# A change to a kernel

A Trainium2 kernel in raw Bass. Each change is traced through the code before it is run; then its result is given, and at the end why.

## The inputs

From the reference program:

~~~python
kernel_name = 'mk_sandwich_d2_jaxref_r8_db4dc8'
~~~

The reference program's inputs, by name, type and shape:

~~~text
L0_attn_x: float32 [8, 512, 128]
L0_attn_wq: float32 [1024, 128]
L0_attn_bq: float32 [1024]
L0_attn_wk: float32 [1024, 128]
L0_attn_bk: float32 [1024]
L0_attn_wv: float32 [1024, 128]
L0_attn_bv: float32 [1024]
L0_attn_wo: float32 [128, 1024]
L0_attn_bo: float32 [128]
L0_ffn_gate_w: float32 [64, 128]
L0_ffn_gate_bias: float32 [64]
L0_ffn_eg_w: float32 [64, 64, 128]
L0_ffn_eu_w: float32 [64, 64, 128]
L0_ffn_ed_w: float32 [64, 128, 64]
L0_ffn_sg_w: float32 [128, 128]
L0_ffn_su_w: float32 [128, 128]
L0_ffn_sd_w: float32 [128, 128]
L1_attn_W_in: float32 [512, 128]
L1_attn_conv_w: float32 [256, 1, 4]
L1_attn_conv_b: float32 [256]
L1_attn_W_xproj: float32 [33, 256]
L1_attn_W_dt: float32 [256, 1]
L1_attn_b_dt: float32 [256]
L1_attn_A_log: float32 [256, 16]
L1_attn_D: float32 [256]
L1_attn_W_out: float32 [128, 256]
L1_ffn_Ws1: float32 [128, 64]
L1_ffn_Ws2: float32 [64, 128]
L1_ffn_W1: float32 [8, 128, 64]
L1_ffn_W2: float32 [8, 64, 128]
L1_ffn_Wr: float32 [128, 8]
~~~

## The kernel

This version passes the check below. Parts that the changes do not touch are left out, as marked.

~~~python
from contextlib import ExitStack
import concourse.bass as bass
from concourse import mybir
F32 = mybir.dt.float32
F32R = mybir.dt.float32r
ALU = mybir.AluOpType
ACT = mybir.ActivationFunctionType
AX = mybir.AxisListType
P = 128
NB = 8
S = 512
NT = S // P
D = 128
H = 16
DK = 64
NP = H // 2
E, G, TG, TK = 64, 8, 4, 6
NHID = 8
WUCH = 8
NJ = 1 + E // 2
DI, DS, DC = 256, 16, 4
NI = DI // P
E2 = 8
NJ2 = 1 + E2 // 2
# ... lines 25 to 27 left out
TAKEN = -3e38
# ... lines 29 to 34 left out
SMALL, NSMALL = columns([
    ("cos", S), ("sin", S), ("bqk", NP * 4), ("bv", NP), ("bo", 1),
    ("gbias", E), ("convw", NI * DC), ("convb", NI), ("wx", NI * 64), ("wdt", NI), ("bdt", NI),
    ("alog", NI * DS), ("dskip", NI), ("wout", NI * D)])
ONCE, NONCE = columns([("eye", P), ("mask", P), ("sel", 1024), ("pick", 33), ("gate", E), ("wr", E2)])
PART_OFF = [0, 512, 1024, 896]
PROB_OFF = [0, 128, 384, 768]
def layers_kernel(nc, x_in, small_in, once_in, wqk_in, wv_in, wo_in, wg_in, wu_in, wd_in, win_in, w1_in, w2_in, out):
    ctx = ExitStack()
    with ctx:
        def sb(name, shape, dt=F32):
            return ctx.enter_context(nc.sbuf_tensor(name, shape, dt))
        small = sb("small", [P, NSMALL])
        def sm(name):
            a, b = SMALL[name]
            return small[:, a:b]
        wv_h, wv_l = sb("wv_h", [P, H * DK], F32R), sb("wv_l", [P, H * DK], F32R)
        wo_h, wo_l = sb("wo_h", [P, NP, D], F32R), sb("wo_l", [P, NP, D], F32R)
        wg_h = sb("wg_h", [P, NJ * P], F32R)
        wu_h = sb("wu_h", [P, NJ * P], F32R)
        win_h, win_l = sb("win_h", [P, 2 * DI], F32R), sb("win_l", [P, 2 * DI], F32R)
        w1_h, w1_l = sb("w1_h", [P, NJ2 * P], F32R), sb("w1_l", [P, NJ2 * P], F32R)
        w2 = sb("w2", [P, NJ2, D])
        gate_h, gate_l = sb("gate_h", [P, E], F32R), sb("gate_l", [P, E], F32R)
        wr_h, wr_l = sb("wr_h", [P, E2], F32R), sb("wr_l", [P, E2], F32R)
        ident_r, mask_r = sb("ident_r", [P, P], F32R), sb("mask_r", [P, P], F32R)
        pick_r = sb("pick_r", [P, 33], F32R)
        sel_r = sb("sel_r", [P, 1024], F32R)
        negA = sb("negA", [P, NI * DS])
        half_neg = sb("half_neg", [P, NT])
        ident = ident_r[:, :].bitcast(F32)
        x0, xA, xB = (sb(n, [P, NT, D]) for n in ("x0", "xA", "xB"))
        class Lane:
            def __init__(lane, n, bank):
                lane.name, lane.bank = n, bank
                lane.xn = sb("xn_" + n, [P, NT, D])
                lane.yT = lane.xn[:, :, :].rearrange("p a b -> p (a b)")
                lane.xT_h, lane.xT_l = sb("xT_h_" + n, [P, S], F32R), sb("xT_l_" + n, [P, S], F32R)
                lane.stats, lane.mv = sb("stats_" + n, [P, NT, 6]), sb("mv_" + n, [P, NT, 2])
                lane.ve, lane.rstd = sb("ve_" + n, [P, NT]), sb("rstd_" + n, [P, NT])
        bk = [ctx.enter_context(nc.psum_tensor(f"bank{i}", [P, S], F32)) for i in range(8)]
# ... lines 76 to 78 left out
                  ("B", F32): sb("work_b", [P, WORKB]), ("B", F32R): sb("workr_b", [P, WORKBR], F32R)}
        sizes = {("A", F32): WORK, ("A", F32R): WORKR, ("B", F32): WORKB, ("B", F32R): WORKBR}
        at = {k: 0 for k in spaces}
        def piece(*dims, dt=F32, lane="A"):
            n = 1
            for d in dims:
                n *= d
            k = (lane, dt)
            assert at[k] + n <= sizes[k], (k, at[k], n)
            a = spaces[k][:, at[k]:at[k] + n]
            at[k] += n
            if len(dims) == 2:
                a = a.rearrange("p (a b) -> p a b", b=dims[1])
            if len(dims) == 3:
                a = a.rearrange("p (a b c) -> p a b c", b=dims[1], c=dims[2])
            return a
        def again(lane, f32=0, f32r=0):
            at[(lane, F32)], at[(lane, F32R)] = f32, f32r
        v = piece(NT, H * DK)
        wqk = piece(2, 2, 4 * P, dt=F32R)
        ropeA, ropeB = piece(S), piece(S)
        q_rot, k_rot = piece(2, S), piece(2, S)
        prob = piece(2, 1280)
        probT = piece(2, 1280)
        o_h, o_l = piece(S, dt=F32R), piece(S, dt=F32R)
        nmax, rsum, rinv = piece(8), piece(8), piece(8)
        again("A", 0, 2 * 2 * 4 * P)
        wd = piece(NJ, D)
        wg_l = piece(NJ * P, dt=F32R)
        wu_l = spaces[("A", F32R)][:, 0:2 * WUCH * P].rearrange("p (a b) -> p a b", b=WUCH * P)
        sg = piece(2, S)
        su = piece(S)
        hid = piece(NHID, S)
        sc = piece(NT, E)
        gm, gr = piece(NT, G + 4), piece(NT, G + 4)
        g8 = piece(NT, 8)
        gmask = piece(NT, G)
        ms, sr = piece(NT, E + 2), piece(NT, E + 2)
        s8 = piece(NT, 8)
        csum = piece(NT)
        comb = piece(NT, E)
        cs = piece(NT, P)
        combT = piece(S, dt=F32R)
        xin = piece(NI, S + DC - 1, lane="B")
        ca, cb, u, sz, xs, delta, du, dBu, Cs = (piece(NI, S, lane="B") for _ in range(9))
        y1 = laneB.yT
        bc_r = piece(S, dt=F32R, lane="B")
        Bs = spaces[("B", F32)][:, 0:NI * S].rearrange("p (a b) -> p a b", b=S)
        dA, hc, hs = xs, ca, cb
        again("B")
        r2, rp2, h2 = (piece(2, S, lane="B") for _ in range(3))
        lg = piece(NT, E2, lane="B")
        v8 = piece(NT, 8, lane="B")
        e2, gate2 = piece(NT, lane="B"), piece(NT, lane="B")
# ... lines 133 to 141 stand in the diff
        wqk_split = nc.dram_tensor("wqk_split", (NP, P, 2, 4 * P), F32, kind="Internal").ap()
# ... lines 143 to 228 stand in the diff
        names = """x_in_ wv_in x_out out_done pow_ask pow_done xn_ready_a xn_turned_a xT_h_done_a xT_l_done_a y_copied_a y_turned_a
            xn_ready_b xn_turned_b xT_h_done_b xT_l_done_b y_copied_b y_turned_b
            dve_seq act_seq wqk0 wqk1 wg_low_in wu_low_in wd_in_ v_made v_kept proj_made rope_terms rope_sum
            s_made max_done exp_done rinv_done norm_done pt_made pt_kept pv_made o_h_done o_l_done wo_made
            x0_used lg_made lg_exp comb_turned comb_ask combT_done g_made u_made silu_done u_kept act1_done c_made hid_done down_made
            xz_made xin_done sz_done conv_done u_done xp_made bc_done dt_made xs_done sp_exp sp_w1 sp_ln delta_done
            spread_made spread_kept dA_done dBu_done scan_done hc_done y_made y1_done y2_done out_made
            l2_made l2_exp l2_ask p2_ask p2_turned pT2_done up2_made relu_done p2_made h2_done down2_made""".split()
        sem = {n: ctx.enter_context(nc.semaphore(n)) for n in names}
        first, last_sem = sem[names[0]], sem[names[-1]]
        NU = NI * DS
        SLOTS = 3 * H
        SPREAD, DECAY, SCAN, READ, SUM = 7, 8, 9, 10, 11
        LC, LD = 6, 7
        B0 = 6
        NEXT = 31
        B_POWER, B_POWER2 = 0, B0 + 23
        WCH = 11
        def turn(A, B, out_dst, x_src=None, x_next=None):
            def rope_bank(n):
                return bk[(2, 3, 4, 1)[n]] if n < 4 else bk[4]
            def value_bank(n):
                return bk[(0, 6, 2, 3)[n % 4]]
            def score_bank(n, qb):
                return bk[(3 * n + (0, 0, 1, 2)[qb]) % 2], P if qb == 1 else 0
            with nc.Block() as block:
                @block.sync
                def _(sp):
                    if A:
                        if x_src is not None:
                            sp.dma_start(x0[:, :, :], x_src.rearrange("o (t p) d -> (o p) t d", p=P)).then_inc(sem["x_in_"], 16)
                        for p in range(NP):
                            if p >= 2:
                                sp.wait_ge(sem["proj_made"], 4 * (p - 1))
                            sp.dma_start(wqk[:, p % 2, :, :].bitcast(F32), wqk_split[p]).then_inc(sem[f"wqk{p % 2}"], 16)
                        def load_wu(c):
                            w = slice(c * WUCH * P, min((c + 1) * WUCH, NJ) * P)
                            if c >= 2:
# ... lines 267 to 272 stand in the diff
                        for c in range(NJ // WCH):
                            w = slice(c * WCH * P, (c + 1) * WCH * P)
                            sp.dma_start(wg_l[:, w].bitcast(F32), wg_low[:, w]).then_inc(sem["wg_low_in"], 16)
                            sp.wait_ge(sem["wg_low_in"], 16 * (c + 1))
                            sp.dma_start(wd[:, c * WCH:(c + 1) * WCH, :].rearrange(flat), wd_in[:, w]).then_inc(sem["wd_in_"], 16)
                            sp.wait_ge(sem["wd_in_"], 16 * (c + 1))
                            if c == 0:
                                sp.wait_ge(sem["wu_low_in"], 16)
                                load_wu(1)
                                if x_next is not None:
                                    if x_src is not None:
                                        sp.wait_ge(sem["x_in_"], 16)
                                    sp.wait_ge(sem["x0_used"], 1)
                                    sp.dma_start(x0[:, :, :], x_next.rearrange("o (t p) d -> (o p) t d", p=P)).then_inc(sem["x_in_"], 16)
                        for c in range(2, -(-NJ // WUCH)):
                            sp.wait_ge(sem["wu_low_in"], 16 * c)
                            load_wu(c)
                    if B:
                        sp.wait_ge(sem["x_out"], 1)
                        sp.dma_start(out_dst.rearrange("o (t p) d -> (o p) t d", p=P), xB[:, :, :]).then_inc(sem["out_done"], 16)
                        sp.wait_ge(sem["out_done"], 16)
                @block.tensor
                def _(pe):
# ... lines 296 to 300 left out
                    def turn_xn(L, k):
                        if L is laneA and x_src is None:
# ... lines 303 to 317 left out
                    def xz(i):
# ... lines 319 to 322 left out
                        c = slice(i * P, (i + 1) * P)
                        mm3(bk[(7, 5)[i % NI]][:, :], win_h[:, c], win_l[:, c], laneB.xT_h[:, :], laneB.xT_l[:, :])\
                            .then_inc(sem["xz_made"], 1)
                    def xproj():
                        wx = sm("wx").rearrange("p (i n) -> p i n", n=64)
# ... lines 328 to 332 left out
                    def spread_row(row):
                        return mm(bk[5][:, :], pick_r[:, row:row + 1].broadcast_to([P, P]), bc_r[:, :], start=True, stop=True)
# ... lines 335 to 358 left out
                    def out_proj():
                        pe.wait_ge(sem["y2_done"], NI)
                        wout = sm("wout").rearrange("p (i n) -> p i n", n=D)
# ... lines 362 to 364 left out
                    def logits2():
                        wait_xT(laneB, 1)
                        for t in range(NT):
                            tt = slice(t * P, (t + 1) * P)
                            last = mm3(bk[5][:, t * E2:(t + 1) * E2], laneB.xT_h[:, tt], laneB.xT_l[:, tt], wr_h[:, :], wr_l[:, :])
# ... lines 370 to 375 left out
                    def up2(j):
                        c = slice(j * P, (j + 1) * P)
# ... lines 378 to 381 left out
                        mm3(bk[3][:, :], w1_h[:, c], w1_l[:, c], laneB.xT_h[:, :], laneB.xT_l[:, :]).then_inc(sem["up2_made"], 1)
                        if j:
# ... lines 384 to 386 left out
                            mm(bk[5][:, :], sel_r[0:E2, (j - 1) * P:j * P], pT2[0:E2, :], start=True, stop=True)\
                                .then_inc(sem["p2_made"], 1)
                    def down2(j):
                        pe.wait_ge(sem["h2_done"], j + 1)
                        k = P if j else 64
                        mm(bk[7][:, :], w2[0:k, j, :], h2[0:k, j % 2, :], start=(j == 0), stop=(j == NJ2 - 1))\
                            .then_inc(sem["down2_made"], 1)
                    def step_b(t):
# ... lines 395 to 406 left out
                        for j in range(1, NJ2):
# ... lines 408 to 413 left out
                    def values(n):
# ... lines 415 to 419 left out
                        tt, cc = slice(t * P, (t + 1) * P), slice(hf * 512, hf * 512 + 512)
                        mm3(value_bank(n)[:, :], laneA.xT_h[:, tt], laneA.xT_l[:, tt], wv_h[:, cc], wv_l[:, cc]).then_inc(sem["v_made"], 1)
                    def project(p, kind):
# ... lines 423 to 427 left out
                        c = slice(kind * P, kind * P + P)
                        mm3(rope_bank(n)[:, :], wqk[:, p % 2, 0, c], wqk[:, p % 2, 1, c], laneA.xT_h[:, :], laneA.xT_l[:, :])\
                            .then_inc(sem["proj_made"], 1)
                    def scores(n, qb):
                        p, r = n // 2, slice(DK * (n % 2), DK * (n % 2) + DK)
# ... lines 433 to 438 left out
                        rows, N = slice(qb * P, (qb + 1) * P), P * (qb + 1)
# ... lines 440 to 442 left out
                        mm(o[:, qb * P:N], ident_r[:, :], mask_r[:, :], start=False, stop=True).then_inc(sem["s_made"], 1)
# ... lines 444 to 456 left out
                    def weigh(p, terms):
# ... lines 458 to 462 left out
                        for kb in range(NT):
                            N = S - kb * P
                            for j in range(2):
                                n = 2 * p + j
                                last = mm(bk[4][DK * j:DK * j + DK, kb * P:S], v[:, kb, n * DK:n * DK + DK],
# ... lines 468 to 470 left out
                    def project_out(p):
                        pe.wait_ge(sem["o_h_done"], p + 1)
                        pe.wait_ge(sem["o_l_done"], p + 1)
                        last = mm3(bk[6][:, :], wo_h[:, p, :], wo_l[:, p, :], o_h, o_l, start=(p == 0), stop=(p == NP - 1))
# ... lines 475 to 482 left out
                    def head(n):
                        pp = (n + 3) // 2
                        more = n % 2 == 1 and pp < NP
                        if n + 1 < H:
# ... lines 487 to 494 left out
                        if n % 2 == 0 and n:
                            weigh(n // 2 - 1, 4 * min(NP, n // 2 + 2))
                        if n + 1 < H:
# ... lines 498 to 511 left out
                    def expert_logits():
                        wait_xT(laneA, 1)
                        for t in range(NT):
                            tt = slice(t * P, (t + 1) * P)
                            last = mm3(bk[4][:, t * E:(t + 1) * E], laneA.xT_h[:, tt], laneA.xT_l[:, tt], gate_h[:, :], gate_l[:, :])
                        last.then_inc(sem["lg_made"], 1)
                    def down(j):
# ... lines 519 to 524 left out
                        mm(bk[6][:, :], wd[:, j, :], hid[:, j % NHID, :], start=(j == 0), stop=(j == NJ - 1)).then_inc(sem["down_made"], 1)
                    def gate_up(j):
                        c = slice(j * P, (j + 1) * P)
# ... lines 528 to 531 left out
                        mm3(bk[j % 2][:, :], wg_h[:, c], wg_l[:, c], laneA.xT_h[:, :], laneA.xT_l[:, :]).then_inc(sem["g_made"], 1)
# ... lines 533 to 536 left out
                        lo = slice(j % WUCH * P, (j % WUCH + 1) * P)
                        mm3(bk[2][:, :], wu_h[:, c], wu_l[:, j // WUCH % 2, lo], laneA.xT_h[:, :], laneA.xT_l[:, :]).then_inc(sem["u_made"], 1)
                    def weights(j):
# ... lines 540 to 548 left out
                        rows = slice(32 * g, 32 * g + 32)
                        mm(bk[4][:, :], sel_r[rows, 64 * el:64 * el + P], combT[rows, :], start=True, stop=True,
                           tile_position=(32 * g, 0)).then_inc(sem["c_made"], 1)
                    def experts(t):
                        if t < NJ:
                            gate_up(t)
                        if 1 <= t - LC < NJ:
                            weights(t - LC)
                        if 0 <= t - LD < NJ:
# ... lines 558 to 577 left out
                    for n in range(H):
# ... lines 579 to 583 left out
                    if A:
                        weigh(NP - 1, 4 * NP)
                        project_out(NP - 1)
# ... lines 587 to 594 left out
                    for j in range(NJ + LD):
# ... lines 596 to 599 left out
                def _(act):
                    ac = nc.scalar.activation
                    def keep_xT(L, k):
                        act.wait_ge(sem["xn_turned_" + L.name], k + 1)
                        ac(L.xT_h[:, :], L.bank[:, :], ACT.Copy).then_inc(sem["xT_h_done_" + L.name], 1)
                    def keep_xin():
                        for i in range(NI):
                            act.wait_ge(sem["xz_made"], i + 1)
                            ac(xin[:, i, DC - 1:], bk[(7, 5)[i]][:, :], ACT.Copy).then_inc(sem["xin_done"], 1)
                    def silus():
# ... lines 610 to 612 left out
                        for i in range(NI):
                            act.wait_ge(sem["conv_done"], i + 1)
                            ac(u[:, i, :], cb[:, i, :], ACT.Silu, bias=sm("convb")[:, i:i + 1]).then_inc(sem["u_done"], 1)
                    def slot(k):
                        if not B:
                            return
                        if k == 3:
# ... lines 620 to 622 left out
                            ac(cb, ca, ACT.Exp, scale=-1.0).then_inc(sem["sp_exp"], 1)
# ... lines 624 to 627 left out
                        if 0 <= m < NU:
                            s = m // 2
                            act.wait_ge(sem["spread_made"], m + 1)
                            if m % 2 == 0:
# ... lines 632 to 635 left out
                                dst = Bs
                            else:
                                if s >= 2:
                                    act.wait_ge(sem["hc_done"], NI * (s - 1))
                                dst = Cs
                            ac(dst[:, s % 2, :], bk[5][:, :], ACT.Copy).then_inc(sem["spread_kept"], 1)
                        m = k - DECAY
                        if 0 <= m < NU:
# ... lines 644 to 648 left out
                            ac(dA[:, m % 2, :], delta[:, i, :], ACT.Exp, scale=negA[:, i * DS + s:i * DS + s + 1])\
                                .then_inc(sem["dA_done"], 1)
                    def step_b(t):
# ... lines 652 to 655 left out
                        if t == 5:
                            act.wait_ge(sem["l2_ask"], 1)
                            ac(gate2, e2, ACT.Exp).then_inc(sem["l2_exp"], 1)
                        for j in range(NJ2):
# ... lines 660 to 664 left out
                        if t == 21:
                            act.wait_ge(sem["down2_made"], NJ2)
                            ac(laneB.yT, bk[7][:, :], ACT.Copy).then_inc(sem["y_copied_b"], 1)
                    def keep_v(n):
                        act.wait_ge(sem["v_made"], n + 1)
                        ac(v[:, n // 2, n % 2 * 512:n % 2 * 512 + 512], value_bank(n)[:, :], ACT.Copy).then_inc(sem["v_kept"], 1)
                    def exps(n, qbs):
                        for qb in qbs:
                            un = 4 * n + qb
                            N = P * (qb + 1)
                            if qb == 0 and n >= 2:
                                act.wait_ge(sem["pt_made"], 3 * (n - 1))
                                act.wait_ge(sem["rinv_done"], n - 1)
                            act.wait_ge(sem["max_done"], un + (2 if qb == 0 else 1))
                            o, c0 = score_bank(n, qb)
                            ac(prob[:, n % 2, PROB_OFF[qb]:PROB_OFF[qb] + N], o[:, c0:c0 + N], ACT.Exp,
                               bias=nmax[:, un % 8:un % 8 + 1], accum_out=rsum[:, un % 8:un % 8 + 1]).then_inc(sem["exp_done"], 1)
                    def keep_turned(n, g):
                        if n >= 2 and g == 0:
                            act.wait_ge(sem["pv_made"], n // 2)
                        act.wait_ge(sem["pt_made"], 3 * n + g + 1)
                        N = 512 if g < 2 else 256
                        ac(probT[:, n % 2, 512 * g:512 * g + N], bk[2 + (3 * n + g) % 2][:, 0:N], ACT.Copy).then_inc(sem["pt_kept"], 1)
# ... lines 688 to 693 stand in the diff
                        if n + 1 < H:
                            exps(n + 1, (0, 1, 2))
                        slot(3 * n)
                        if n % 2 == 0 and n:
                            keep_o(n // 2 - 1)
                        if n + 1 < H:
                            exps(n + 1, (3,))
                        keep_turned(n, 0)
                        keep_turned(n, 1)
                        slot(3 * n + 1)
                        keep_turned(n, 2)
                        slot(3 * n + 2)
                    if A:
                        keep_xT(laneA, 0)
                        for n in range(4):
                            keep_v(n)
                    if B:
                        keep_xT(laneB, 0)
                    if A:
                        for n in range(4, 2 * NT):
# ... lines 714 to 719 left out
                    for n in range(H):
# ... lines 721 to 725 left out
                    if A:
                        keep_o(NP - 1)
                        act.wait_ge(sem["wo_made"], NP)
                        ac(laneA.yT, bk[6][:, :], ACT.Identity, bias=sm("bo")).then_inc(sem["y_copied_a"], 1)
                    if B:
                        act.wait_ge(sem["out_made"], 1)
                        ac(laneB.yT, bk[3][:, :], ACT.Copy).then_inc(sem["y_copied_b"], 1)
                    if A:
                        keep_xT(laneA, 1)
                        act.wait_ge(sem["lg_made"], 1)
                        ac(sc.rearrange(flat), bk[4][:, 0:NT * E], ACT.Exp, scale=-1.0).then_inc(sem["lg_exp"], 1)
                    for j in range(NJ + LD):
                        if A and j < NJ:
# ... lines 739 to 745 left out
                            ac(su, bk[2][:, :], ACT.Copy).then_inc(sem["u_kept"], 1)
                        step_b(j - B0)
                    if A:
                        act.wait_ge(sem["down_made"], NJ)
                        if B:
                            act.wait_ge(sem["x_out"], 1)
                        ac(laneB.yT, bk[6][:, :], ACT.Copy).then_inc(sem["y_copied_a"], 1)
                @block.vector
                def _(dve):
                    V = nc.vector
                    seq = [0]
                    def link(ins):
                        seq[0] += 1
                        ins.then_inc(sem["dve_seq"], 1)
                        dve.wait_ge(sem["dve_seq"], seq[0])
                    asked = [0]
                    def ask_norm(L, rows):
                        for t in range(NT):
                            ins = V.bn_stats(L.stats[:, t, :], rows(t))
                        link(ins)
                        for t in range(NT):
                            ins = V.bn_aggr(L.mv[:, t, :], L.stats[:, t, :])
                        link(ins)
# ... lines 769 to 773 left out
                    def norm_x(L, x, turn):
                        dve.wait_ge(sem["pow_done"], turn)
                        for t in range(NT):
                            ins = V.tensor_scalar(L.xn[:, t, :], x[:, t, :], L.mv[:, t, 0:1], L.rstd[:, t:t + 1], ALU.subtract, ALU.mult)
                        ins.then_inc(sem["xn_ready_" + L.name], 1)
                    def keep_xT(L, k):
                        dve.wait_ge(sem["xT_h_done_" + L.name], k + 1)
                        V.tensor_tensor(L.xT_l[:, :], L.bank[:, :], L.xT_h[:, :].bitcast(F32), ALU.subtract)\
# ... lines 782 to 785 left out
                    def add_y(L, dst, src, turn):
                        dve.wait_ge(sem["pow_done"], turn)
                        for t in range(NT):
                            ins = V.tensor_scalar(L.xn[:, t, :], L.bank[:, t * P:(t + 1) * P], L.mv[:, t, 0:1], L.rstd[:, t:t + 1],
                                                  ALU.subtract, ALU.mult)
                        link(ins)
                        return V.tensor_tensor(dst[:, :, :], src[:, :, :], L.xn[:, :, :], ALU.add)
                    cw = sm("convw").rearrange("p (i c) -> p i c", c=DC)
                    def conv(c):
                        if c == 0:
                            dve.wait_ge(sem["xin_done"], NI)
                        src, dst = (ca, cb) if c % 2 else (cb, ca)
                        for i in range(NI):
                            if c == 0:
                                ins = V.tensor_scalar(ca[:, i, :], xin[:, i, 0:S], cw[:, i, 0:1], None, ALU.mult)
                            else:
                                ins = V.scalar_tensor_tensor(dst[:, i, :], xin[:, i, c:c + S], cw[:, i, c:c + 1], src[:, i, :],
                                                             ALU.mult, ALU.add)
                            if c == DC - 1:
                                ins.then_inc(sem["conv_done"], 1)
                        if c < DC - 1:
                            link(ins)
                    def slot(k):
                        if not B:
                            return
                        if k == 1:
# ... lines 812 to 814 left out
                            V.tensor_tensor(bc_r[64:128, :], bk[7][0:64, :], bc_r[0:64, :].bitcast(F32), ALU.subtract).then_inc(sem["bc_done"], 1)
                        if k == 2:
                            dve.wait_ge(sem["dt_made"], 1)
                            for i in range(NI):
                                V.tensor_scalar(xs[:, i, :], bk[5][:, :], sm("wdt")[:, i:i + 1], sm("bdt")[:, i:i + 1], ALU.mult, ALU.add)\
                                 .then_inc(sem["xs_done"], 1)
                        if k == 4:
# ... lines 822 to 824 left out
                            link(V.scalar_tensor_tensor(cb, ca, 1.0, cb, ALU.subtract, ALU.subtract))
                        if k == 6:
                            dve.wait_ge(sem["sp_ln"], 1)
                            link(V.tensor_tensor(delta, delta, cb, ALU.subtract))
                            link(V.scalar_tensor_tensor(delta, xs, 0.0, delta, ALU.max, ALU.add))
                            V.tensor_tensor(du, delta, u, ALU.mult).then_inc(sem["delta_done"], 1)
                        m = k - SCAN
                        if 0 <= m < NU:
# ... lines 833 to 836 left out
                            V.tensor_tensor_scan(hs[:, m % 2, :], dA[:, m % 2, :], dBu[:, m % 2, :], 0.0, ALU.mult, ALU.add)\
                             .then_inc(sem["scan_done"], 1)
                        m = k - READ
                        if 0 <= m < NU:
# ... lines 841 to 845 left out
                            V.tensor_tensor(hc[:, i, :], hs[:, m % 2, :], Cs[:, s % 2, :], ALU.mult).then_inc(sem["hc_done"], 1)
# ... lines 847 to 855 left out
                    def gate_y():
                        dve.wait_ge(sem["y_made"], DS)
                        dve.wait_ge(sem["y1_done"], DS)
                        for i in range(NI):
                            ins = V.scalar_tensor_tensor(cb[:, i, :], u[:, i, :], sm("dskip")[:, i:i + 1], y1 if i else bk[7][:, :], ALU.mult, ALU.add)
                        link(ins)
                        dve.wait_ge(sem["sz_done"], NI)
                        for i in range(NI):
                            V.tensor_tensor(ca[:, i, :], cb[:, i, :], sz[:, i, :], ALU.mult).then_inc(sem["y2_done"], 1)
                    def hidden2(j):
# ... lines 866 to 869 left out
                        if j:
                            dve.wait_ge(sem["p2_made"], j)
                            link(V.tensor_tensor(rp2[:, j % 2, :], r, bk[5][:, :], ALU.mult))
                            V.tensor_tensor(h2[:, j % 2, :], rp2[:, j % 2, :], r, ALU.mult).then_inc(sem["h2_done"], 1)
                        else:
                            V.tensor_tensor(h2[:, 0, :], r, r, ALU.mult).then_inc(sem["h2_done"], 1)
                    b_turn = [0]
                    def step_b(t):
# ... lines 878 to 883 left out
                        if t == 4:
                            dve.wait_ge(sem["l2_made"], 1)
                            link(V.tensor_copy(lg.rearrange(flat), bk[5][:, 0:NT * E2]))
                            for i in range(NT):
                                ins = V.max(v8[:, i, :], lg[:, i, :])
                            link(ins)
                            V.tensor_tensor(e2, v8[:, :, 1], v8[:, :, 0], ALU.subtract).then_inc(sem["l2_ask"], 1)
                        if t == 5:
                            hidden2(0)
                        if t == 6:
# ... lines 894 to 898 left out
                            V.tensor_tensor(pr2, pr2, gate2.rearrange("p (a o) -> p a o", o=1).broadcast_to([P, NT, E2]), ALU.mult)\
# ... lines 900 to 903 left out
                        for j in range(1, NJ2):
# ... lines 905 to 910 left out
                    def rope_term(p, kind):
# ... lines 912 to 914 left out
                        tab = sm("sin" if kind % 2 else "cos")
                        bias = sm("bqk")[:, n:n + 1]
                        if m >= 1:
                            dve.wait_ge(sem["rope_sum"], m)
                        dst = ropeB if kind % 2 else ropeA
                        V.scalar_tensor_tensor(dst, rope_bank(n)[:, :], bias, tab, ALU.add, ALU.mult).then_inc(sem["rope_terms"], 1)
# ... lines 921 to 932 left out
                    def keep_o(p):
                        dve.wait_ge(sem["o_h_done"], p + 1)
                        V.scalar_tensor_tensor(o_l, bk[4][:, :], sm("bv")[:, p:p + 1], o_h.bitcast(F32), ALU.add, ALU.subtract)\
# ... lines 936 to 943 left out
                    def head(n):
                        pp = (n + 3) // 2
                        more = n % 2 == 1 and pp < NP
                        if n + 1 < H:
# ... lines 948 to 952 left out
                        if n + 1 < H:
# ... lines 954 to 961 left out
                        if n + 1 < H:
# ... lines 963 to 966 left out
                    def route():
                        s2 = sc.rearrange(flat)
# ... lines 969 to 973 left out
                        link(V.tensor_tensor(sc, sc, sm("gbias").rearrange("p (o e) -> p o e", o=1).broadcast_to([P, NT, E]), ALU.add))
                        link(V.tensor_reduce(gm[:, :, 0:G], sc.rearrange("p a (g e) -> p a g e", e=E // G), AX.X, ALU.max))
                        for t in range(NT):
                            ins = V.max(g8[:, t, :], gm[:, t, :])
                        link(ins)
                        for t in range(NT):
                            ins = V.match_replace(gr[:, t, :], g8[:, t, :], gm[:, t, :], TAKEN)
                        link(ins)
                        link(V.tensor_scalar(gmask, gr[:, :, 0:G], TAKEN, None, ALU.is_equal))
                        for t in range(NT):
                            ins = V.tensor_tensor(ms[:, t, 0:E].rearrange("p (g e) -> p g e", e=E // G),
                                                  sc[:, t, :].rearrange("p (g e) -> p g e", e=E // G),
                                                  gmask[:, t, :].rearrange("p (g o) -> p g o", o=1).broadcast_to([P, G, E // G]), ALU.mult)
                        link(ins)
                        for t in range(NT):
                            ins = V.max(s8[:, t, :], ms[:, t, :])
                        link(ins)
                        for t in range(NT):
                            ins = V.match_replace(sr[:, t, :], s8[:, t, :], ms[:, t, :], TAKEN)
                        link(ins)
                        link(V.scalar_tensor_tensor(comb, sr[:, :, 0:E], TAKEN, ms[:, :, 0:E], ALU.is_equal, ALU.mult))
# ... lines 995 to 997 left out
                        link(V.tensor_tensor(comb, comb, csum.rearrange("p (a o) -> p a o", o=1).broadcast_to([P, NT, E]), ALU.mult))
                        for t in range(NT):
                            c4 = cs[:, t, :].rearrange("p (g h e) -> p g h e", h=2, e=16)
                            ins = V.tensor_copy(c4[:, :, 0, :].bitcast(F32R), comb[:, t, :].rearrange("p (g e) -> p g e", e=16))
                        link(ins)
                        for t in range(NT):
                            c4 = cs[:, t, :].rearrange("p (g h e) -> p g h e", h=2, e=16)
                            ins = V.tensor_tensor(c4[:, :, 1, :], comb[:, t, :].rearrange("p (g e) -> p g e", e=16), c4[:, :, 0, :], ALU.subtract)
                        ins.then_inc(sem["comb_ask"], 1)
                    def weighted(j):
# ... lines 1008 to 1012 left out
                        V.tensor_tensor(hid[:, j % NHID, :], hid[:, j % NHID, :], bk[4][:, :], ALU.mult).then_inc(sem["hid_done"], 1)
# ... lines 1014 to 1016 left out
                    if x_src is not None:
# ... lines 1018 to 1038 left out
                    for n in range(H):
# ... lines 1040 to 1044 left out
                    if A:
                        keep_o(NP - 1)
                    if B:
                        gate_y()
                    if A:
                        ay = ask_y(laneA, 0)
                        ins = add_y(laneA, xA, x0, ay)
                        ins.then_inc(sem["x0_used"], 1)
# ... lines 1053 to 1066 left out
                    for j in range(NJ + LD):
                        if A and 1 <= j - LC < NJ:
                            weighted(j - LC)
                        step_b(j - B0)
                        if x_next is not None and j == NEXT:
                            dve.wait_ge(sem["x_in_"], 32 if x_src is not None else 16)
                            ax = ask_x(laneA, x0)
                        if x_next is not None and j == NEXT + 1:
                            norm_x(laneA, x0, ax)
                @block.gpsimd
                def _(pool):
# ... lines 1078 to 1083 left out
                    def slot(k):
                        m = k - DECAY
                        if B and 0 <= m < NU:
# ... lines 1087 to 1092 left out
                            Q.tensor_tensor(dBu[:, m % 2, :], du[:, i, :], Bs[:, s % 2, :], ALU.mult).then_inc(sem["dBu_done"], 1)
# ... lines 1094 to 1099 left out
                    def normalise(n):
                        pool.wait_ge(sem["rinv_done"], n + 1)
                        for qb in range(NT):
                            a = prob[:, n % 2, PROB_OFF[qb]:PROB_OFF[qb] + P * (qb + 1)]
                            c = 4 * (n % 2) + qb
                            Q.tensor_scalar(a, a, rinv[:, c:c + 1], 0.0, ALU.mult, ALU.add).then_inc(sem["norm_done"], 1)
# ... lines 1106 to 1111 left out
                    def head(n):
                        pp = (n + 3) // 2
                        slot(3 * n)
                        if n and n % 2 == 0 and n // 2 + 1 < NP:
                            rope_sum(2 * (n // 2 + 1) + 1)
                        slot(3 * n + 1)
                        if n % 2 == 1 and pp < NP:
                            rope_sum(2 * pp)
                        if n + 1 < H:
                            normalise(n + 1)
                        slot(3 * n + 2)
                    def gated(j):
# ... lines 1124 to 1127 left out
                        Q.tensor_tensor(hid[:, j % NHID, :], sg[:, j % 2, :], su, ALU.mult).then_inc(sem["act1_done"], 1)
                    if B:
                        power(laneB)
                    if x_src is not None:
# ... lines 1132 to 1136 left out
                    for n in range(H):
# ... lines 1138 to 1147 left out
                    for j in range(NJ + LD):
                        if B and j in (B_POWER, B_POWER2):
                            power(laneB)
                        if x_next is not None and j == NEXT:
                            power(laneA)
                        if A and j < NJ:
                            gated(j)
            nc.all_engine_barrier(sems_to_clear=range(first.num, last_sem.num + 1))
        turn(True, False, None, x_src=x_in[0:1], x_next=x_in[1:2])
# ... lines 1157 to 1160 left out
def kernel(**inputs):
# ... lines 1162 to 1166 left out
    half = DK // 2
    theta = (f32(10000.0) ** (np.arange(0, DK, 2, dtype=f32) / f32(DK))).astype(f32)
    freqs = (np.arange(S, dtype=f32)[:, None] * (f32(1.0) / theta)[None, :]).astype(f32)
    emb = np.concatenate([freqs, freqs], axis=-1).T
    sign = np.where(np.arange(DK) % 2 == 0, f32(-1), f32(1))[:, None]
    cos, sin = np.tile(np.cos(emb), (2, 1)), np.tile(np.sin(emb) * sign, (2, 1))
    r = np.arange(P)
    sel = (np.arange(1024)[None, :] // 64 == (r % 16)[:, None]).astype(f32)
    small = {
        "eye": np.eye(P, dtype=f32), "mask": np.where(r[None, :] > r[:, None], f32(MASKED), f32(0)),
        "cos": cos, "sin": sin, "sel": sel,
        "pick": ((r % 64)[:, None] == np.arange(33)[None, :]).astype(f32),
    }
    swap = np.arange(H * DK) ^ 1
    def by_pair(w):
        return w.T.reshape(D, NP, P)
    wq, wk, bq, bk_ = a["L0_attn_wq"], a["L0_attn_wk"], a["L0_attn_bq"], a["L0_attn_bk"]
    wqk = np.stack([by_pair(w) for w in (wq, wq[swap], wk, wk[swap])], axis=2).reshape(D, NP * 4 * P)
    small["bqk"] = np.stack([t.reshape(NP, P).T for t in (bq, bq[swap], bk_, bk_[swap])], axis=2)
    small["bv"] = a["L0_attn_bv"].reshape(NP, P).T
    small["bo"] = a["L0_attn_bo"].reshape(D, 1)
    small["gbias"] = np.broadcast_to(a["L0_ffn_gate_bias"], (P, E))
    small["convw"] = a["L1_attn_conv_w"].reshape(NI, P, DC).transpose(1, 0, 2)
    small["convb"] = a["L1_attn_conv_b"].reshape(NI, P).T
    wx = a["L1_attn_W_xproj"]
    wx = np.concatenate([wx[1:], wx[:1], np.zeros((31, DI), f32)], axis=0)
    small["wx"] = wx.T.reshape(NI, P, 64).transpose(1, 0, 2)
    small["wdt"] = a["L1_attn_W_dt"].reshape(NI, P).T
    small["bdt"] = a["L1_attn_b_dt"].reshape(NI, P).T
    small["alog"] = a["L1_attn_A_log"].reshape(NI, P, DS).transpose(1, 0, 2)
    small["dskip"] = a["L1_attn_D"].reshape(NI, P).T
    small["wout"] = a["L1_attn_W_out"].T.reshape(NI, P, D).transpose(1, 0, 2)
    small["gate"] = a["L0_ffn_gate_w"].T
    small["wr"] = a["L1_ffn_Wr"]
    packed, packed_once = (np.concatenate([np.ascontiguousarray(small[n]).reshape(P, -1) for n in names], axis=1)
# ... lines 1202 to 1205 left out
    w1 = np.concatenate([a["L1_ffn_Ws1"], np.zeros((D, 64), f32), a["L1_ffn_W1"].transpose(1, 0, 2).reshape(D, -1)], axis=1)
    w2 = np.concatenate([a["L1_ffn_Ws2"], np.zeros((64, D), f32), a["L1_ffn_W2"].reshape(-1, D)], axis=0)
    arrays = {
        "x": a["L0_attn_x"], "small": packed, "once": packed_once, "wqk": wqk, "wv": a["L0_attn_wv"].T,
        "wo": a["L0_attn_wo"].T.reshape(NP, P, D).transpose(1, 0, 2).reshape(P, NP * D),
        "wg": up(a["L0_ffn_sg_w"].T, a["L0_ffn_eg_w"]), "wu": up(a["L0_ffn_su_w"].T, a["L0_ffn_eu_w"]),
        "wd": wd.reshape(NJ, P, D).transpose(1, 0, 2).reshape(P, NJ * D),
        "win": a["L1_attn_W_in"].T, "w1": w1, "w2": w2.reshape(NJ2, P, D).transpose(1, 0, 2).reshape(P, NJ2 * D),
# ... lines 1214 to 1216 left out
    for name, t in arrays.items():
        t = np.ascontiguousarray(t)
        feeds[f"in_{name}"] = t
        args.append(nc.dram_tensor(f"in_{name}", t.shape, mybir.dt.from_np(t.dtype), kind="ExternalInput").ap())
    args.append(nc.dram_tensor("out_x", (NB, S, D), F32, kind="ExternalOutput").ap())
# ... lines 1222 to 1224 left out
~~~

## The check

Each version is built for the chip and then run in the instruction-level simulator with its race detector on. The run must end, and the outputs must be finite and agree with the reference within bounds. A version can fail by a data race, a semaphore race, a deadlock, NaN or inf, wrong values, a read of memory that it has not written, or a refusal by the build. The simulator fills memory that was never written with NaN and refuses most reads of bytes that still belong to an earlier tile. The race detector takes semaphore waits and drains, with what follows from them, as order. Queue order serves between TensorE's matmuls and transposes, except in the row-tile case below; on another engine it does not order a compute instruction's write after an earlier compute instruction's read, whatever the distance. It also counts as data races, when nothing orders them, two engines on one PSUM bank and 32-partition quadrant, reads included; two matmuls from different row tiles of one tiling mode into one bank and quadrant; and two Pool instructions in which different Q7 cores both read or both write the same 16 partitions, the cores being counted from each operand's start partition. A wait on an engine's compute instruction covers its earlier compute instructions. Most reads of SBUF or PSUM bytes last written under another tensor's name are refused, padding included.

## Change 1, to the kernel above

~~~diff
--- before.py
+++ after.py
@@ -133,9 +133,13 @@
         pr2 = piece(NT, E2, lane="B")
         pT2 = piece(S, dt=F32R, lane="B")
         again("A")
-        raw, raw2 = piece(NJ * P), piece(NJ * P)
+        again("B")
+        raw_wg, raw_wu = piece(NJ * P), piece(NJ * P)
         once = piece(NONCE)
-        raw_h, raw_l = piece(1024, dt=F32R), piece(1024, dt=F32R)
+        raw_wv, raw_qk, raw_wo = piece(H * DK, lane="B"), piece(NP * 4 * P, lane="B"), piece(H * DK, lane="B")
+        raw_win, raw_w1 = piece(2 * DI, lane="B"), piece(NJ2 * P, lane="B")
+        HALF = NJ * P // 2
+        passing = [piece(HALF, dt=F32R) for _ in range(3)]
         def on(name):
             a, b = ONCE[name]
             return once[:, a:b]
@@ -143,86 +147,89 @@
         wg_low, wu_low = (nc.dram_tensor(n, (P, NJ * P), F32, kind="Internal").ap() for n in ("wg_low", "wu_low"))
         flat = "p a b -> p (a b)"
         SCALE = DK ** -0.5
-        names0 = ["w_in", "store_low", "small_in_", "split_h", "split_l", "store_qk"]
-        s0 = {n: ctx.enter_context(nc.semaphore(n)) for n in names0}
         NQK = NP * 4 * P // 1024
+        def pass_on(r):
+            return passing[(r + 1) % 3]
+        jobs = [(raw_wv, "wv", wv_h[:, :], wv_l[:, :], None)]
+        jobs += [(raw_qk[:, 1024 * c:1024 * c + 1024], "qk", pass_on(c)[:, 0:1024], pass_on(c)[:, 1024:2048], c) for c in range(NQK)]
+        jobs += [(raw_wo, "wo", wo_h[:, :, :].rearrange(flat), wo_l[:, :, :].rearrange(flat), None),
+                 (raw_win, "win", win_h[:, :], win_l[:, :], None), (raw_w1, "w1", w1_h[:, :], w1_l[:, :], None)]
+        for n, (name, raw, high) in enumerate((("wg", raw_wg, wg_h), ("wu", raw_wu, wu_h))):
+            for c in range(2):
+                w, r = slice(c * HALF, c * HALF + HALF), NQK + 2 * n + c
+                jobs.append((raw[:, w], name, high[:, w], pass_on(r), r))
+        s0 = {n: ctx.enter_context(nc.semaphore(n)) for n in
+              ("small_in_", "once_in", "wv_in_", "qk_in_", "wo_in_", "win_in_", "w1_in_", "wg_in_", "wu_in_", "w2_in_",
+               "split_h", "split_l", "negA_done", "parts_out", "low_out_g", "low_out_u")}
+        PARTS = NP * 2 * 16
         with nc.Block() as block:
-            loads = [(raw[:, 0:1024], wv_in, wv_h[:, :], wv_l[:, :]),
-                     (raw[:, 1024:2048], wo_in, wo_h[:, :, :].rearrange("p a b -> p (a b)"), wo_l[:, :, :].rearrange("p a b -> p (a b)")),
-                     (raw[:, 2048:2560], win_in, win_h[:, :], win_l[:, :]),
-                     (raw[:, 2560:3200], w1_in, w1_h[:, :], w1_l[:, :]),
-                     (raw2[:, :], wg_in, wg_h[:, :], wg_l),
-                     (raw[:, :], wu_in, wu_h[:, :], wg_l)]
-            qk_loads = [(raw[:, 1024 * (c % 2):1024 * (c % 2) + 1024], wqk_in[:, 1024 * c:1024 * c + 1024]) for c in range(NQK)]
-            NL = len(loads)
             @block.sync
             def _(sp):
-                sp.dma_start(small[:, :], small_in).then_inc(s0["small_in_"], 16)
-                sp.dma_start(once, once_in).then_inc(s0["small_in_"], 16)
-                sp.wait_ge(s0["small_in_"], 32)
-                for dst, src, _, _ in loads:
-                    if src is wu_in:
-                        sp.wait_ge(s0["split_l"], 4)
-                    sp.dma_start(dst, src).then_inc(s0["w_in"], 16)
-                sp.wait_ge(s0["split_l"], NL - 1)
-                sp.dma_start(wg_low, wg_l.bitcast(F32)).then_inc(s0["store_low"], 16)
-                sp.wait_ge(s0["w_in"], 16 * NL)
-                sp.wait_ge(s0["split_l"], NL)
-                sp.dma_start(wu_low, wg_l.bitcast(F32)).then_inc(s0["store_low"], 16)
-                sp.dma_start(w2[:, :, :].rearrange("p a b -> p (a b)"), w2_in).then_inc(s0["small_in_"], 16)
-                for c, (dst, src) in enumerate(qk_loads):
-                    sp.wait_ge(s0["split_l"], NL + c - 1 if c else NL)
-                    sp.dma_start(dst, src).then_inc(s0["w_in"], 16)
-                    sp.wait_ge(s0["w_in"], 16 * (NL + c + 1))
-                    sp.wait_ge(s0["split_l"], NL + c + 1)
-                    for h in range(2):
-                        for part, t in ((0, raw_h), (1, raw_l)):
-                            sp.dma_start(wqk_split[2 * c + h, :, part, :], t[:, 512 * h:512 * h + 512].bitcast(F32)).then_inc(s0["store_qk"], 16)
-                    sp.wait_ge(s0["store_qk"], 64 * (c + 1))
-                sp.wait_ge(s0["small_in_"], 48)
-                sp.wait_ge(s0["store_low"], 32)
+                for dst, src, name in ((raw_wv, wv_in, "wv_in_"), (raw_qk, wqk_in, "qk_in_"), (small[:, :], small_in, "small_in_"),
+                                       (once, once_in, "once_in"), (raw_wo, wo_in, "wo_in_"),
+                                       (raw_win, win_in, "win_in_"), (raw_w1, w1_in, "w1_in_"), (raw_wg, wg_in, "wg_in_"),
+                                       (raw_wu, wu_in, "wu_in_"), (w2[:, :, :].rearrange(flat), w2_in, "w2_in_")):
+                    sp.dma_start(dst, src).then_inc(s0[name], 16)
+                for n, (_, name, high, low, r) in enumerate(jobs):
+                    if name == "qk":
+                        sp.wait_ge(s0["split_l"], n + 1)
+                        for h in range(2):
+                            for part, src in ((0, high), (1, low)):
+                                sp.dma_start(wqk_split[2 * r + h, :, part, :], src[:, 512 * h:512 * h + 512].bitcast(F32))\
+                                    .then_inc(s0["parts_out"], 16)
+                    elif r is not None:
+                        sp.wait_ge(s0["split_l"], n + 1)
+                        dst, out_sem = (wg_low, "low_out_g") if name == "wg" else (wu_low, "low_out_u")
+                        c = (r - NQK) % 2
+                        sp.dma_start(dst[:, c * HALF:c * HALF + HALF], low.bitcast(F32)).then_inc(s0[out_sem], 16)
+                sp.wait_ge(s0["parts_out"], PARTS)
+                sp.wait_ge(s0["low_out_g"], 32)
+                sp.wait_ge(s0["w2_in_"], 16)
+            def wait_passed(eng, r):
+                if r is not None and r >= 3:
+                    if r - 3 < NQK:
+                        eng.wait_ge(s0["parts_out"], 64 * (r - 2))
+                    else:
+                        eng.wait_ge(s0["low_out_g"], 16 * (r - 2 - NQK))
             @block.scalar
             def _(act):
-                for n, (t, _, hi, _) in enumerate(loads):
-                    act.wait_ge(s0["w_in"], 16 * (NL if n == NL - 1 else NL - 1))
-                    nc.scalar.activation(hi, t, ACT.Copy).then_inc(s0["split_h"], 1)
-                for c, (t, _) in enumerate(qk_loads):
-                    act.wait_ge(s0["w_in"], 16 * (NL + c + 1))
-                    if c:
-                        act.wait_ge(s0["store_qk"], 64 * c)
-                    th, tr = (w.rearrange("p (a k n) -> p a k n", k=2, n=2 * P) for w in (raw_h, t))
-                    nc.scalar.activation(th[:, :, 0, :], tr[:, :, 0, :], ACT.Copy, scale=SCALE)
-                    nc.scalar.activation(th[:, :, 1, :], tr[:, :, 1, :], ACT.Copy).then_inc(s0["split_h"], 1)
-                act.wait_ge(s0["small_in_"], 32)
-                nc.scalar.activation(negA[:, :], sm("alog"), ACT.Exp).then_inc(s0["split_h"], 1)
-                act.wait_ge(s0["split_h"], NL + NQK + 1)
+                for raw, name, high, _, r in jobs:
+                    act.wait_ge(s0[name + "_in_"], 16)
+                    if name == "qk":
+                        wait_passed(act, r)
+                        th, tr = (w.rearrange("p (a k n) -> p a k n", k=2, n=2 * P) for w in (high, raw))
+                        nc.scalar.activation(th[:, :, 0, :], tr[:, :, 0, :], ACT.Copy, scale=SCALE)
+                        nc.scalar.activation(th[:, :, 1, :], tr[:, :, 1, :], ACT.Copy).then_inc(s0["split_h"], 1)
+                    else:
+                        nc.scalar.activation(high, raw, ACT.Copy).then_inc(s0["split_h"], 1)
+                act.wait_ge(s0["small_in_"], 16)
+                nc.scalar.activation(negA[:, :], sm("alog"), ACT.Exp).then_inc(s0["negA_done"], 1)
+                act.wait_ge(s0["negA_done"], 1)
                 nc.scalar.mul(negA[:, :], negA[:, :], -1.0)
             @block.vector
             def _(dve):
-                for n, (t, _, hi, lo) in enumerate(loads):
+                for n, (raw, name, high, low, r) in enumerate(jobs):
                     dve.wait_ge(s0["split_h"], n + 1)
-                    if n == NL - 1:
-                        dve.wait_ge(s0["store_low"], 16)
-                    nc.vector.tensor_tensor(lo, t, hi.bitcast(F32), ALU.subtract).then_inc(s0["split_l"], 1)
-                for c, (t, _) in enumerate(qk_loads):
-                    dve.wait_ge(s0["split_h"], NL + c + 1)
-                    if c:
-                        dve.wait_ge(s0["store_qk"], 64 * c)
-                    tl, tr, th = (w.rearrange("p (a k n) -> p a k n", k=2, n=2 * P) for w in (raw_l, t, raw_h))
-                    for k, factor in ((0, SCALE), (1, 1.0)):
-                        ins = nc.vector.scalar_tensor_tensor(tl[:, :, k, :], tr[:, :, k, :], factor, th[:, :, k, :].bitcast(F32),
-                                                             ALU.mult, ALU.subtract)
+                    if name == "qk":
+                        tl, tr, th = (w.rearrange("p (a k n) -> p a k n", k=2, n=2 * P) for w in (low, raw, high))
+                        for k, factor in ((0, SCALE), (1, 1.0)):
+                            ins = nc.vector.scalar_tensor_tensor(tl[:, :, k, :], tr[:, :, k, :], factor, th[:, :, k, :].bitcast(F32),
+                                                                 ALU.mult, ALU.subtract)
+                    else:
+                        wait_passed(dve, r)
+                        ins = nc.vector.tensor_tensor(low, raw, high.bitcast(F32), ALU.subtract)
                     ins.then_inc(s0["split_l"], 1)
-                dve.wait_ge(s0["small_in_"], 32)
-                nc.vector.tensor_copy(gate_h[:, :], on("gate")).then_inc(s0["split_l"], 1)
-                nc.vector.tensor_copy(wr_h[:, :], on("wr")).then_inc(s0["split_l"], 1)
-                dve.wait_ge(s0["split_l"], NL + NQK + 2)
-                nc.vector.tensor_tensor(gate_l[:, :], on("gate"), gate_h[:, :].bitcast(F32), ALU.subtract)
-                nc.vector.tensor_tensor(wr_l[:, :], on("wr"), wr_h[:, :].bitcast(F32), ALU.subtract)
-                for t, name in ((ident_r, "eye"), (mask_r, "mask"), (pick_r, "pick"), (sel_r, "sel")):
-                    nc.vector.tensor_copy(t[:, :], on(name))
-                bq = sm("bqk").rearrange("p (a k) -> p a k", k=4)[:, :, 0:2]
-                nc.vector.tensor_scalar(bq, bq, SCALE, None, ALU.mult)
+                    if n == 0:
+                        dve.wait_ge(s0["once_in"], 16)
+                        for t, name in ((ident_r, "eye"), (mask_r, "mask"), (pick_r, "pick"), (sel_r, "sel"), (gate_h, "gate")):
+                            nc.vector.tensor_copy(t[:, :], on(name))
+                        nc.vector.tensor_copy(wr_h[:, :], on("wr")).then_inc(s0["once_in"], 1)
+                        dve.wait_ge(s0["once_in"], 17)
+                        nc.vector.tensor_tensor(gate_l[:, :], on("gate"), gate_h[:, :].bitcast(F32), ALU.subtract)
+                        nc.vector.tensor_tensor(wr_l[:, :], on("wr"), wr_h[:, :].bitcast(F32), ALU.subtract)
+                        dve.wait_ge(s0["small_in_"], 16)
+                        bq = sm("bqk").rearrange("p (a k) -> p a k", k=4)[:, :, 0:2]
+                        nc.vector.tensor_scalar(bq, bq, SCALE, None, ALU.mult)
             @block.gpsimd
             def _(pool):
                 nc.gpsimd.memset(half_neg[:, :], -0.5)
@@ -267,6 +274,8 @@
                                 sp.wait_ge(sem["u_made"], WUCH * (c - 1))
                             sp.dma_start(wu_l[:, c % 2, 0:w.stop - w.start].bitcast(F32), wu_low[:, w]).then_inc(sem["wu_low_in"], 16)
                         sp.wait_ge(sem["proj_made"], 4 * NP)
+                        if x_src is not None:
+                            sp.wait_ge(s0["low_out_u"], 32)
                         load_wu(0)
                         sp.wait_ge(sem["pv_made"], NP)
                         sp.wait_ge(sem["wo_made"], NP)
@@ -688,6 +697,8 @@
                     def keep_o(p):
                         if p:
                             act.wait_ge(sem["wo_made"], p)
+                        elif x_src is not None:
+                            act.wait_ge(s0["low_out_u"], 32)
                         act.wait_ge(sem["pv_made"], p + 1)
                         ac(o_h, bk[4][:, :], ACT.Identity, bias=sm("bv")[:, p:p + 1]).then_inc(sem["o_h_done"], 1)
                     def head(n):
~~~

### Trace

1. Hunks in order.
 - Hunk 1 (line 133): `again("B")` is added. raw_wg/raw_wu and once sit in lane A F32. Five raw pieces sit in lane B. `passing` is three F32R pieces of HALF, replacing raw_h/raw_l.
 - Hunk 2 (lines 143 to 228): `jobs` replaces loads/qk_loads, with one semaphore per load, plus split_h, split_l, negA_done, parts_out, low_out_g and low_out_u. The SP, ACT and DVE setup streams are rewritten.
 - Hunk 3 (line 267): SP waits low_out_u 32 before `load_wu(0)` in the first turn.
 - Hunk 4 (line 688): ACT waits low_out_u 32 before the first `o_h`.

2. Space. HALF = 33*128/2 = 2112.
 - The passing pieces cover F32R columns 0-2112, 2112-4224 and 4224-6336. The same space later holds wqk (2048), wg_l (4224) and combT (512), ending at 6784, so 6336 fits.
 - Lane A F32 needs 8448 + NONCE (128+128+1024+33+64+8 = 1385) = 9833. The attention pieces alone need 4096+1024+2048+2560+2560+24 = 12312. This fits.
 - Lane B needs 1024+4096+1024+512+640 = 7296. xin and nine pieces need 1030+9216 = 10246. This fits.

3. Job list. NQK = 8*512/1024 = 4.
 - n=0 is wv. n=1..4 are qk with r=0..3. n=5, 6, 7 are wo, win and w1. n=8, 9 are wg with r=4, 5. n=10, 11 are wu with r=6, 7.
 - `passing[(r + 1) % 3]` gives slots 1, 2, 0, 1, 2, 0, 1, 2 for r=0..7.
 - Every reuse is three r apart, which matches the `r - 3` in `wait_passed`.

4. Loads. Each of the ten DMAs has its own semaphore and a private destination. ACT waits `s0[name + "_in_"]` at 16 before each read. wg and wu are read in two halves after their one full load. No wait here can be met by a different DMA.

5. split_h and split_l. ACT increments split_h once per job, in order. DVE waits n+1, then increments split_l once per job. SP waits split_l n+1 only for the storing jobs. For qk, DVE reads both raw and high, and its split_l increment follows that, so a store starts after both parts are written. One engine produces each count, so these close.

6. once_in with mixed increments. The DMA adds 16. DVE waits 16, and only then `.then_inc(s0["once_in"], 1)`, followed by a wait for 17. The +1 cannot help to meet the 16, and DVE is the only waiter. The copies into gate_h and the others precede the wr_h copy, and the wait on that copy covers them. The counts are in order. The Trainium skill advises one dedicated semaphore for DMA, so the mixing is unusual, but no printed line turns it into an ambiguity.

7. bq and negA. DVE scales bqk after small_in_ 16, while ACT reads alog, which is other columns of `small`. negA's Exp is waited for through negA_done before the `mul`. This pair is sound.

8. Deadlock question: can ACT's `wait_passed` starve SP?
 - At r=3 ACT needs parts_out 64, produced by job n=1's four stores. Those need split_l 2, which needs split_h 2, already made.
 - At r=6, `r - 3` = 3 is below 4, so DVE waits 64*4 = 256, whose stores need only split_l 5.
 - At r=7 DVE waits low_out_g 16*(7-2-4) = 16, whose store needs split_l 9.
 - No cycle appears.

9. Is parts_out 64 really "the stores of r=0 are done"?
 - SP issues four stores for r=0, each `.then_inc(s0["parts_out"], 16)`. It then waits only `split_l` 3 and issues four more for r=1 on the same semaphore, then four more for r=2 after split_l 4.
 - Between those groups the old line `sp.wait_ge(s0["store_qk"], 64 * (c + 1))` is gone, so nothing makes SP wait for completion.
 - ACT gets ahead freely: r=0, 1, 2 go to slots 1, 2, 0 with no `wait_passed`, because `r >= 3` is false. Then at r=3 it waits parts_out 64.
 - By then up to twelve stores, worth 192, may be outstanding together.

10. Does DMA order rescue it? The Trainium skill's DMA page says that completion is not FIFO per issuing engine, that up to 16 engines post their +1 separately, and that two DMAs in flight sharing a semaphore let a threshold be reached by the later one's early increments. So increments from r=1's stores can supply part of the 64 while one of r=0's stores is still reading slot 1. ACT's `nc.scalar.activation(th...)` for r=3 then writes slot 1 (columns 2112-4160) under that read. The wait can be met by different sets of increments.

11. The other thresholds. For r=4, DVE waits 64*2 = 128 of a possible 256 in flight. For r=5 it waits 192 of 256. For r=6 it waits 256, the full total, which is unambiguous. For r=7 it waits low_out_g 16, with the r=4 and r=5 stores possibly both in flight, because SP issues them without a wait for completion between. That is the same flaw. SP's own final waits, 256, 32 and 16 (w2_in_), are complete totals and sound.

12. Tail stores of wu_low. SP leaves the block with r=6 and r=7 possibly still reading slots 1 and 2 (2112-6336).
 - The first turn's wqk uses 0-2048, within slot 0, whose last store (r=5) is covered by low_out_g 32.
 - o_h and o_l (2048-3072) overlap slot 1. ACT waits low_out_u 32 before the first o_h, and o_l waits `o_h_done`.
 - wg_l and wu_low's readers follow SP's low_out_u wait.
 - 32 is the whole total, so this deferred wait holds.

13. Weighing. Spaces, pairings and the deferred low_out_u wait hold up. The partial waits on parts_out (64, 128, 192) and on low_out_g (16) rest on shared counts with several DMAs outstanding. The first met is ACT's wait for 64 at r=3, in the setup block. The ambiguity is in the program on its face, while the overwrite of slot 1 depends on timing. The forecast is therefore a semaphore race on parts_out, with a data race on the passing buffer as the alternative reading.

Verdict before the run: it fails with a semaphore race (chance of passing: 12 in 100).

### Result

The version failed with a semaphore race.

~~~text
SemaphoreRace: Activation (I-108) waits for semaphore $113 parts_out >= 64, which can be met by SP (I-63) (incremented it to 16), SP (I-64) (incremented it to 32), SP (I-65) (incremented it to 48), SP (I-66) (incremented it to 64) and also by SP (I-73) (incremented it to 144), SP (I-74) (incremented it to 160), SP (I-75) (incremented it to 176), SP (I-76) (incremented it to 192): on hardware the wait may pass after either.
~~~

## Trying a fix

Steps 9 to 11 found it. SP (I-63) to (I-66) are r=0's stores; SP (I-73) to (I-76), reaching 144 to 192, are r=2's. Activation (I-108) is the r=3 wait. Separate counts per r are needed, including for `low_out_g` at 16.

~~~diff
--- before.py
+++ after.py
@@ -161,6 +161,7 @@
         s0 = {n: ctx.enter_context(nc.semaphore(n)) for n in
               ("small_in_", "once_in", "wv_in_", "qk_in_", "wo_in_", "win_in_", "w1_in_", "wg_in_", "wu_in_", "w2_in_",
-               "split_h", "split_l", "negA_done", "parts_out", "low_out_g", "low_out_u")}
-        PARTS = NP * 2 * 16
+               "split_h", "split_l", "negA_done", "low_out_u", *(f"out{r}" for r in range(NQK + 2)))}
+        def wait_out(eng, r):
+            eng.wait_ge(s0[f"out{r}"], 64 if r < NQK else 16)
         with nc.Block() as block:
             @block.sync
@@ -177,19 +178,16 @@
                             for part, src in ((0, high), (1, low)):
                                 sp.dma_start(wqk_split[2 * r + h, :, part, :], src[:, 512 * h:512 * h + 512].bitcast(F32))\
-                                    .then_inc(s0["parts_out"], 16)
+                                    .then_inc(s0[f"out{r}"], 16)
                     elif r is not None:
                         sp.wait_ge(s0["split_l"], n + 1)
-                        dst, out_sem = (wg_low, "low_out_g") if name == "wg" else (wu_low, "low_out_u")
+                        dst, out_sem = (wg_low, f"out{r}") if name == "wg" else (wu_low, "low_out_u")
                         c = (r - NQK) % 2
                         sp.dma_start(dst[:, c * HALF:c * HALF + HALF], low.bitcast(F32)).then_inc(s0[out_sem], 16)
-                sp.wait_ge(s0["parts_out"], PARTS)
-                sp.wait_ge(s0["low_out_g"], 32)
+                for r in range(NQK + 2):
+                    wait_out(sp, r)
                 sp.wait_ge(s0["w2_in_"], 16)
             def wait_passed(eng, r):
                 if r is not None and r >= 3:
-                    if r - 3 < NQK:
-                        eng.wait_ge(s0["parts_out"], 64 * (r - 2))
-                    else:
-                        eng.wait_ge(s0["low_out_g"], 16 * (r - 2 - NQK))
+                    wait_out(eng, r - 3)
             @block.scalar
             def _(act):
~~~

Each of `out0` to `out3` receives exactly 64, `out4` and `out5` exactly 16, and every wait asks for its full total, so no other store can meet it. Slot reuse still waits for the job three earlier. Four semaphores are added on balance. The remaining risks are their number and a hidden fault behind the first, such as the mixed `once_in` count or the deferred `low_out_u` wait. Chance of passing: 86 in 100.

The patched version passed the check.

The run confirms that one full total per r, 64 or 16, closes every partial wait on the stores, the one on `low_out_g` included; no run tested that hunk alone, and the patched version was not run on a chip. The patch cures the fault and keeps the slot rotation and the overlap of stores, at four more semaphores. `low_out_u` stays shared, but both its waits ask for the whole 32. Separate counts per r are one cure and not the only one: an SP wait for each group's running total before it issues the next group would also close the partial waits, but it would give up the overlap of stores.

## Why change 1 failed

A wait for part of a shared count identifies a group of DMAs only if later groups are issued after that wait or after the counted increments. The DMA page of the Trainium skill gives the ground: completion is not FIFO per issuing engine. Before the change `sp.wait_ge(s0["store_qk"], 64 * (c + 1))` closed each group. A chip could be harmed too: ACT may overwrite slot 1 under r=0's store, spoiling `wqk_split`; not run.

The trace in hindsight. Steps 9 and 10 decided it, with the right threshold and job. Step 10 is false where it says that ACT's activation "then writes slot 1 (columns 2112-4160)": at r=3 ACT writes only `pass_on(c)[:, 0:1024]`, columns 2112 to 3136; DVE writes 3136 to 4160. Step 10 blamed r=1's increments, while the message lists a later group, r=2's by the arithmetic; both belong to the same flaw. The message does not name the other partial waits of step 11; the patched version has none of them. It leaves the mixed `once_in` count of step 6 as it was and passed, so the check accepts that; the chip is not settled by it.

To carry over. When a change drops the wait between groups of DMAs that increment one semaphore, check each partial threshold on it: if a later group's increments are ordered neither after that wait nor after the increments it counts, the count does not say which group has finished.
